# Four-stage block: additive attention, local attention, state-space scan, mixture of experts

A Trainium2 kernel in raw Bass, and a series of changes to it. Each change is traced through the code, then its result is given.

The kernel keeps a 128 by 2048 fp32 activation in SBUF and passes it through additive attention, local attention, a state-space scan and a set of experts. In `state_space`, chunks of 512 columns are projected on the tensor engine, convolved on the vector engine and activated on the scalar engine. `delta_in` then drains the `dpre_mm` and `bc_mm` banks, and the vector engine splits `bc` into three bf16 layers in `parts`. For each half of 1024 columns and each of 16 states, `spread` broadcasts rows of `parts` into banks 4 to 7, the scalar engine copies them out, the vector engine scans, the GPSIMD engine multiplies and `add` accumulates in banks 0 to 3. Every engine has its own instruction stream, and counting semaphores order each producer before its consumers.

## The inputs

The reference program's inputs, by name, type and shape:

~~~text
L0_attn_hidden_states: float32 [8, 256, 128]
L0_attn_Wq: float32 [128, 128]
L0_attn_bq: float32 [128]
L0_attn_Wqa: float32 [128, 16]
L0_attn_bqa: float32 [16]
L0_attn_Wk: float32 [128, 128]
L0_attn_bk: float32 [128]
L0_attn_Wka: float32 [128, 16]
L0_attn_bka: float32 [16]
L0_attn_Wt: float32 [128, 128]
L0_attn_bt: float32 [128]
L0_ffn_Wqkv: float32 [6, 128, 3072]
L0_ffn_q_scale: float32 [6, 64]
L0_ffn_k_scale: float32 [6, 64]
L0_ffn_Wo: float32 [6, 1024, 128]
L0_ffn_ln_g: float32 [6, 128]
L0_ffn_ln_b: float32 [6, 128]
L0_ffn_W1: float32 [6, 128, 682]
L0_ffn_b1: float32 [6, 682]
L0_ffn_W2: float32 [6, 341, 128]
L0_ffn_b2: float32 [6, 128]
L1_attn_W_left: float32 [256, 128]
L1_attn_conv_w: float32 [256, 1, 4]
L1_attn_conv_b: float32 [256]
L1_attn_W_delta: float32 [256, 256]
L1_attn_b_delta: float32 [256]
L1_attn_W_B: float32 [16, 256]
L1_attn_W_C: float32 [16, 256]
L1_attn_A_log: float32 [16]
L1_attn_W_right: float32 [256, 128]
L1_attn_ln_g: float32 [256]
L1_attn_ln_b: float32 [256]
L1_attn_W_out: float32 [128, 256]
L1_ffn_gate_w: float32 [128, 8]
L1_ffn_w1: float32 [8, 128, 512]
L1_ffn_w2: float32 [8, 512, 128]
~~~

## The kernel

This version passes the check below. Parts that the changes do not touch are left out, as marked.

~~~python
from contextlib import ExitStack
import numpy as np
import concourse.bass as bass
from concourse import mybir
F32 = mybir.dt.float32
ALU = mybir.AluOpType
ACT = mybir.ActivationFunctionType
AX = mybir.AxisListType
B, S, C = 8, 256, 128
T = B * S
CH = 512
NCH = T // CH
H0, DH0 = 16, 8
DEPTH, HEADS, DH, WIN = 6, 16, 64, 32
INNER = HEADS * DH
NP = HEADS // 2
UNIT = 512
NU = T // UNIT
DI = 341
FB = [(0, 128), (128, 128), (256, DI - 256)]
LN_EPS = 1e-5
NEG = -3.0e37
ONE_OVER_C = 1.0 / C
DN, DS = 256, 16
E8, CAP, HID = 8, 64, 512
ACT_SET = "natural_log_exp_and_others"
def view(buf, col, *pattern, p0=0, rows=128):
    a = buf[p0:p0 + rows, 0:1]
    return bass.AP(a.tensor, a.offset + col, [[a.ap[0][0], rows]] + [list(x) for x in pattern])
class Pool:
    def __init__(self, nc):
        self.nc, self.sems, self.mem, self.used = nc, ExitStack(), ExitStack(), []
    def __enter__(self):
        return self
    def __exit__(self, *e):
        self.mem.close()
        with self.nc.Block() as block:
            @block.sync
            def _(sp):
                for s in self.used:
                    sp.sem_clear(s)
        self.sems.close()
    def sb(self, name, cols, rows=128):
        return self.mem.enter_context(self.nc.sbuf_tensor(name, [rows, cols], F32))
    def banks(self, name):
        return [self.mem.enter_context(self.nc.psum_tensor(f"{name}{i}", [128, CH], F32)) for i in range(8)]
    def sem(self, name):
        self.used.append(self.sems.enter_context(self.nc.semaphore(name)))
        return self.used[-1]
class Chain:
    def __init__(self, eng, sem):
        self.eng, self.sem, self.n = eng, sem, 0
    def __call__(self, ins):
        ins.then_inc(self.sem, 1)
        self.n += 1
        self.eng.wait_ge(self.sem, self.n)
class Norm:
    def __init__(self, m, con, tag, scratch=None):
        self.mean, self.cen, self.sq, self.var, self.rs0, self.rs, self.out = con.norm_sems
        self.n = con.norms_before * NCH
        con.norms_before += 1
        self.c, self.q = scratch or (m.sb(f"{tag}_c", T), m.sb(f"{tag}_q", T))
    def tensor(self, pe, ones, banks, src, ready):
        for c in range(NCH):
            ready(c)
            pe.matmul(banks[c][:, :], ones[:, :], src[:, c * CH:(c + 1) * CH],
                      start=True, stop=True).then_inc(self.mean, 1)
        for c in range(NCH):
            pe.wait_ge(self.sq, self.n + c + 1)
            pe.matmul(banks[NCH + c][:, :], ones[:, :], self.q[:, c * CH:(c + 1) * CH],
                      start=True, stop=True).then_inc(self.var, 1)
    def vector_centre(self, dve, banks, src):
        for c in range(NCH):
            s = slice(c * CH, (c + 1) * CH)
            dve.wait_ge(self.mean, self.n + c + 1)
            dve.tensor_tensor(self.c[:, s], src[:, s], banks[c][:, :], ALU.subtract).then_inc(self.cen, 1)
    def scalar(self, act, banks, eps):
# ... lines 78 to 81 left out
        for c in range(NCH):
            s = slice(c * CH, (c + 1) * CH)
            act.wait_ge(self.var, self.n + c + 1)
            act.activation(self.q[:, s], banks[NCH + c][:, :], ACT.Ln, bias=eps).then_inc(self.rs0, 1)
            act.wait_ge(self.rs0, self.n + c + 1)
            act.activation(self.q[:, s], self.q[:, s], ACT.Exp, scale=-0.5).then_inc(self.rs, 1)
    def vector_scale(self, dve, dst, add_to=None, added=None):
        def add(c):
            s = slice(c * CH, (c + 1) * CH)
            dve.wait_ge(self.out, self.n + c + 1)
            dve.tensor_tensor(add_to[:, s], add_to[:, s], dst[:, s], ALU.add).then_inc(added, 1)
# ... lines 93 to 101 left out
def load(eng, sem, pairs):
    for to, of in pairs:
        eng.dma_start(to, of).then_inc(sem, 16)
    return 16 * len(pairs)
def additive_attention(nc, io, x, con):
    scale = 1.0 / float(np.sqrt(DH0))
    with Pool(nc) as m:
# ... lines 109 to 132 left out
        def _(sp):
            load(sp, s_load, pairs)
        @block.tensor
        def _(pe):
            pe.wait_ge(s_load, n_load)
            n1.tensor(pe, con.ones, bank, x, lambda c: None)
            for c in range(NCH):
                pe.wait_ge(n1.out, n1.n + c + 1)
                pe.matmul(bank[c][:, :], wq[:, :], h[:, c * CH:(c + 1) * CH], start=True, stop=True).then_inc(s_qmm, 1)
                pe.matmul(bank[4 + c][:, :], wk[:, :], h[:, c * CH:(c + 1) * CH], start=True, stop=True).then_inc(s_kmm, 1)
            for turn, (src, wgt, done) in enumerate(((q, wqa, s_q), (k, wka, s_mqk))):
                for c in range(NCH):
                    pe.wait_ge(done, c + 1 if turn == 0 else 2 * c + 2)
                    pe.matmul(bank[c][0:H0, :], wgt[:, :], src[:, c * CH:(c + 1) * CH],
                              start=True, stop=True).then_inc(s_score, 1)
                for c in range(NCH):
                    pe.wait_ge(s_exp, turn * B + 2 * c + 2)
# ... lines 150 to 152 left out
                    pe.matmul(bank[c][:, 0:2], con.head8[:, :], sm[:, 2 * c:2 * c + 2],
                              start=True, stop=True).then_inc(s_wide, 1)
            for c in range(NCH):
                pe.wait_ge(s_wv, 2 * c + 2)
                pe.matmul(bank[c][:, :], wt[:, :], h[:, c * CH:(c + 1) * CH], start=True, stop=True).then_inc(s_tmm, 1)
            pe.wait_ge(s_y, NCH)
            n2.tensor(pe, con.ones, bank, prod, lambda c: None)
        @block.scalar
        def _(act):
# ... lines 162 to 164 left out
            for c in range(NCH):
                act.wait_ge(s_qmm, c + 1)
                act.activation(q[:, c * CH:(c + 1) * CH], bank[c][:, :], ACT.Identity, bias=bias[:, 0:1]).then_inc(s_q, 1)
            for c in range(NCH):
                act.wait_ge(s_kmm, c + 1)
                act.activation(k[:, c * CH:(c + 1) * CH], bank[4 + c][:, :], ACT.Identity, bias=bias[:, 1:2]).then_inc(s_k, 1)
            for turn in range(2):
                for b in range(B):
                    if b % 2 == 0:
                        act.wait_ge(s_low, turn * NCH + b // 2 + 2)
                    act.activation(w[:, b * S:b * S + S], bank[b // 2][0:H0, (b % 2) * S:(b % 2) * S + S], ACT.Exp,
                                   scale=scale, bias=low[:, b:b + 1], accum_out=sm[:, b:b + 1]).then_inc(s_exp, 1)
            for b in range(B):
                if b % 2 == 0:
                    act.wait_ge(s_pooled, NCH + b // 2 + 1)
                act.activation(h[:, b * S:(b + 1) * S], q[:, b * S:(b + 1) * S], ACT.Copy,
                               scale=pool_k[:, b:b + 1]).then_inc(s_wv, 1)
            n2.scalar(act, bank, con.eps)
        @block.vector
        def _(dve):
            dve.wait_ge(s_load, n_load)
            n1.vector_centre(dve, bank, x)
            n1.vector_scale(dve, h)
            dve.tensor_scalar(sb[:, :], sbias[:, :], scale, None, ALU.mult).then_inc(s_low, 1)
            dve.wait_ge(s_low, 1)
            for turn, (src, pooled) in enumerate(((q, pool_q), (k, pool_k))):
# ... lines 191 to 224 left out
def need(eng, sem, value):
    if not isinstance(value, int) or value > 0:
        eng.wait_ge(sem, value)
# ... lines 228 to 235 left out
        def _(pe):
            n.tensor(pe, con.ones, banks, src, lambda c: None)
        @block.scalar
        def _(act):
            nc.scalar.preload_act_table_set(ACT_SET)
            n.scalar(act, banks, con.eps)
        @block.vector
        def _(dve):
            n.vector_centre(dve, banks, src)
            n.vector_scale(dve, dst, add_to, s_add)
def local_attention(nc, io, x, con):
    NI = DEPTH * NU
    LAST = NI - 1
    with Pool(nc) as m:
        y = m.sb("y_t", T)
        ps = m.mem.enter_context(nc.psum_tensor("f_ps", [128, 8 * CH], F32))
# ... lines 252 to 262 left out
        KOFF = UNIT + WIN
# ... lines 264 to 275 left out
        GBANK = (2, 0, 1)
# ... lines 277 to 293 left out
        def weights(sp, r, t):
# ... lines 295 to 304 left out
            need(sp, sem["w2_mm"], t)
            sp.dma_start(w2[:, :], io["f_w2"][r]).then_inc(sem["w2"], 16)
        def first_loads(sp):
            load(sp, sem["const"], consts)
            weights(sp, 0, 0)
# ... lines 310 to 313 left out
        def _(sp):
            with sp.Fori(1, DEPTH) as r:
                weights(sp, r, r * NU)
        @block.tensor
        def _(pe):
            def gather(sm_, value):
                if not isinstance(value, int) or value > 0:
                    pe.wait_ge(sm_, value)
                    pe.sem_inc(sem["seen"], 1)
            def values(i, q):
                need(pe, sem["xs"], i + 1)
                need(pe, sem[f"wv{q // 4}"], (i // NU) * 16 + 16)
                need(pe, sem["v"], i * 8 + q)
                if q == 7:
                    need(pe, sem["ln2"], i)
                if q == 0:
                    need(pe, sem["gelu"], i * 3 - 6 + 1 + G0)
                pe.matmul(bank(2), xs[:, 128 * (q % 4):128 * (q % 4) + 128], wv[:, CH * (q // 4):CH * (q // 4) + CH],
                          start=True, stop=True).then_inc(sem["v_mm"], 1)
            def project(i, j):
                need(pe, sem["xs"], i + 1)
                need(pe, sem[f"wqk{j // 4}"], (i // NU) * 32 + 32)
                if j == 0:
                    need(pe, sem["gelu"], i * 3 - 6 + 3 + G0)
                need(pe, sem["ln"], i * 8 + j)
                pe.matmul(bank(0), wq[:, 128 * j:128 * j + 128], xs[:, :], start=True, stop=True)
                pe.matmul(bank(1), wk[:, 128 * j:128 * j + 128], xs[:, :], start=True, stop=True).then_inc(sem["a_mm"], 1)
            def norms(i, j):
                need(pe, sem["sq"], i * 8 + j + 1)
                pe.matmul(bank(0), same_head[:, :], sq[:, 0:UNIT], start=True, stop=True)
                pe.matmul(bank(1), same_head[:, :], sq[:, UNIT:], start=True, stop=True).then_inc(sem["n_mm"], 1)
            def scores(i, j):
                gather(sem["qk"], i * 8 + j + 1)
# ... lines 347 to 355 left out
            def turn(i, j):
                need(pe, sem["p"], i * 8 + j + 1)
                need(pe, sem["ptz"], i * 8 + j)
                for t in range(4):
                    mm = pe.transpose(view(ps, 6 * CH + 128 * t, [1, 128]), s[j % 2][:, 128 * t:128 * t + 128], ident[:, :])
                mm.then_inc(sem["t_mm"], 1)
# ... lines 362 to 384 left out
            def mean(i):
                need(pe, sem["xs2"], i + 1)
                pe.matmul(bank(3), con.ones[:, :], xs2[:, :], start=True, stop=True).then_inc(sem["mean"], 1)
            def variance(i, run):
                need(pe, sem["sq2"], i + 1)
                if run:
                    need(pe, sem["v"], i * 8 + 8 + 7)
                pe.matmul(bank(2), con.ones[:, :], sq2[:, :], start=True, stop=True).then_inc(sem["var"], 1)
            def gate_mm(i, f):
                if f == 0:
                    need(pe, sem["xn"], i + 1)
                    need(pe, sem["w1"], (i // NU) * 16 + 16)
                f0, n = FB[f]
                pe.matmul(view(ps, GBANK[f] * CH, [1, CH], rows=n), w1[:, DI + f0:DI + f0 + n], xn[:, :],
                          start=True, stop=True).then_inc(sem["g_mm"], 1)
            def hid_mm(i, f):
                if f:
                    need(pe, sem["hid"], i * 3 + f + H0_)
                f0, n = FB[f]
                pe.matmul(view(ps, 3 * CH, [1, CH], rows=n), w1[:, f0:f0 + n], xn[:, :],
                          start=True, stop=True).then_inc(sem["h_mm"], 1)
            def w2_mm(i):
                need(pe, sem["w2"], (i // NU) * 16 + 16)
                need(pe, sem["hid"], i * 3 + 3 + H0_)
                for f, (f0, n) in enumerate(FB):
                    mm = pe.matmul(bank(3), w2[0:n, f * C:f * C + C], hid[0:n, f * UNIT:f * UNIT + UNIT],
                                   start=(f == 0), stop=(f == 2))
                mm.then_inc(sem["w2_mm"], 1)
# ... lines 413 to 460 left out
        def _(act):
# ... lines 462 to 470 left out
            def raw_copy(i, j):
                need(act, sem["a_mm"], i * 8 + j + 1)
                need(act, sem["shuf"], i * 8 + j)
                need(act, sem["straight"], i * 8 + j)
                act.activation(view(raw, 0, [UNIT, 2], [1, UNIT]), bank(0, 2), ACT.Copy).then_inc(sem["raw"], 1)
                need(act, sem["raw"], i * 8 + j + 1)
                need(act, sem["n_mm"], i * 8 + j)
                act.activation(sq[:, :], raw[:, :], ACT.Square).then_inc(sem["sq"], 1)
            def inverse_norm(i, j):
                need(act, sem["n_mm"], i * 8 + j + 1)
                need(act, sem["qk"], i * 8 + j)
                act.activation(view(rn, 0, [UNIT, 2], [1, UNIT]), bank(0, 2), ACT.Ln, scale=float(2.0 ** 20)).then_inc(sem["ln"], 1)
                need(act, sem["ln"], i * 8 + j + 1)
                act.activation(rn[:, :], rn[:, :], ACT.Exp, scale=-0.5, bias=con.lift).then_inc(sem["rn"], 1)
            def spread(i, j):
                need(act, sem["t_mm"], i * 8 + j + 1)
                need(act, sem["pv_mm"], i * 8 + j)
                act.activation(view(ptz, 32, [96, 8], [1, 32]), view(ps, 6 * CH + 32, [64, 8], [1, 32]), ACT.Copy)
                act.activation(view(ptz, 0, [96, 8], [1, 32]), view(ps, 6 * CH, [64, 8], [1, 32]), ACT.Copy,
                               scale=halves[:, 0:1])
                act.activation(view(ptz, 64, [96, 7], [1, 32]), view(ps, 6 * CH + 64, [64, 7], [1, 32]), ACT.Copy,
                               scale=halves[:, 1:2]).then_inc(sem["ptz"], 1)
            def out_copy(i, j):
                need(act, sem["pv_mm"], i * 8 + j + 1)
                if j == 0:
                    need(act, sem["wo_mm"], i)
                act.activation(o[:, UNIT * j:UNIT * j + UNIT], bank(7), ACT.Copy).then_inc(sem["o"], 1)
            def gelu(i, f):
                n = FB[f][1]
                need(act, sem["g_mm"], i * 3 + f + 1)
                act.activation(gate[0:n, f * UNIT:f * UNIT + UNIT], view(ps, GBANK[f] * CH, [1, CH], rows=n),
                               ACT.Gelu, bias=fcol[0:n, 5 + f:6 + f]).then_inc(sem["gelu"], 1)
            def slot(i, j, run, more, before):
                k = i - 1
# ... lines 505 to 520 left out
                if run:
                    need(act, sem["shift"], i * 8 + j + 1)
                    act.activation(s[j % 2][:, :], s[j % 2][:, :], ACT.Exp, scale=8.0).then_inc(sem["exp"], 1)
                if has and j != 5:
                    value_copy(u, a)
                if before and j == 5:
                    need(act, sem["scaled"], k + 1)
                    act.activation(xn[:, :], xn[:, :], ACT.Identity, scale=fcol[:, 0:1], bias=fcol[:, 1:2]).then_inc(sem["xn"], 1)
                if had2:
                    out_copy(u2, b2)
# ... lines 531 to 534 left out
                if before and j == 4:
                    need(act, sem["var"], k + 1)
                    act.activation(sq2[:, :], bank(2), ACT.Ln, bias=con.eps).then_inc(sem["ln2"], 1)
                    need(act, sem["ln2"], k + 1)
                    act.activation(sq2[:, :], sq2[:, :], ACT.Exp, scale=-0.5).then_inc(sem["rs2"], 1)
                if before and j == 5:
                    gelu(k, 0)
# ... lines 542 to 554 left out
            def slot(i, j, run, more, before):
                has, u, a = (run, i, j + 2) if j < 6 else (more, i + 1, j - 6)
                if has:
                    straight(u, a)
            iterations(pool, slot)
        @block.vector
        def _(dve):
            def shift_in(to, unit, done):
                dve.tensor_scalar(to[0:64, :], y[0:64, bass.ds(unit * UNIT, UNIT)], 1.0, None, ALU.mult)
                for b in range(2):
                    mm = dve.tensor_scalar(to[64:128, b * S + 1:b * S + S], y[64:128, bass.ds(unit * UNIT + b * S, S - 1)],
                                           1.0, None, ALU.mult)
                mm.then_inc(done, 1)
# ... lines 568 to 584 left out
            def normalise(i, j):
                need(dve, sem["rot"], i * 8 + j + 1)
                need(dve, sem["rn"], i * 8 + j + 1)
                dve.scalar_tensor_tensor(out=view(qk[j % 2], 0, [KOFF, 2], [1, UNIT]), in0=view(rn, 0, [UNIT, 2], [1, UNIT]),
                                         scalar=1e12, in1=view(rot, 0, [UNIT, 2], [1, UNIT]),
                                         op0=ALU.min, op1=ALU.mult).then_inc(sem["qk"], 1)
# ... lines 591 to 610 left out
            def hidden(i, f):
                n = FB[f][1]
                need(dve, sem["h_mm"], i * 3 + f + 1)
                need(dve, sem["gelu"], i * 3 + f + 1 + G0)
                dve.scalar_tensor_tensor(out=hid[0:n, f * UNIT:f * UNIT + UNIT], in0=view(ps, 3 * CH, [1, CH], rows=n),
                                         scalar=fcol[0:n, 2 + f:3 + f], in1=gate[0:n, f * UNIT:f * UNIT + UNIT],
                                         op0=ALU.add, op1=ALU.mult).then_inc(sem["hid"], 1)
            def slot(i, j, run, more, before):
# ... lines 619 to 643 left out
                if before and j == 3:
                    need(dve, sem["gelu"], k * 3 + G0)
                    dve.tensor_scalar(fcol[:, :], cols[:, bass.ds((k // NU) * 13 + 4, 9)], 1.0, None, ALU.mult).then_inc(sem["fcol"], 1)
                    need(dve, sem["mean"], k + 1)
                    need(dve, sem["xs2"], k + 1)
# ... lines 649 to 675 left out
def state_space(nc, io, x, con):
    BF16 = mybir.dt.bfloat16
    K = DN // 128
    with Pool(nc) as m:
        ps = m.mem.enter_context(nc.psum_tensor("s_ps", [128, 8 * CH], F32))
# ... lines 681 to 688 left out
        parts = m.mem.enter_context(nc.sbuf_tensor("s_parts", [96, T], BF16))
        bc_part = m.mem.enter_context(nc.sbuf_tensor("s_bcpart", [32, T], BF16))
        pick = m.mem.enter_context(nc.sbuf_tensor("s_pick", [96, 2 * DS * C], BF16))
# ... lines 692 to 709 left out
        H = T // 2
        @block.tensor
        def _(pe):
            pe.wait_ge(sem["load"], n_load)
            for c in range(NCH):
                for k in range(K):
                    if c >= 2:
                        pe.wait_ge(sem["left"], 2 * (c - 2) + k + 1)
                    pe.matmul(bank(2 * (c % 2) + k), wl[:, 128 * k:128 * k + 128], z[:, c * CH:c * CH + CH],
                              start=True, stop=True).then_inc(sem["left_mm"], 1)
                for k in range(K):
                    if c:
                        pe.wait_ge(sem["gate"], 2 * (c - 1) + k + 1)
                    pe.matmul(bank(4 + k), wr[:, 128 * k:128 * k + 128], z[:, c * CH:c * CH + CH],
                              start=True, stop=True).then_inc(sem["right_mm"], 1)
            for c in range(NCH):
                pe.wait_ge(sem["xl"], 2 * c + 2)
                for k in range(K):
                    if c >= 2:
                        pe.wait_ge(sem["dpre"], 2 * (c - 2) + k + 1)
                    else:
                        pe.wait_ge(sem["left"], 2 * (c + 2) + k + 1)
                    for r in range(K):
                        mm = pe.matmul(bank(2 * (c % 2) + k), wd[:, r * DN + 128 * k:r * DN + 128 * k + 128],
                                       xl[:, part(r, c)], start=(r == 0), stop=(r == K - 1))
                    mm.then_inc(sem["dpre_mm"], 1)
                if c >= 2:
                    pe.wait_ge(sem["bc"], c - 1)
                for r in range(K):
                    mm = pe.matmul(bank(6 + c % 2, rows=32), wbc[:, 32 * r:32 * r + 32], xl[:, part(r, c)],
                                   start=(r == 0), stop=(r == K - 1))
                mm.then_inc(sem["bc_mm"], 1)
            pe.wait_ge(sem["split"], 6 * NCH)
            pe.wait_ge(sem["pick"], 1)
            pe.wait_ge(sem["dpre"], 2 * NCH)
            pe.wait_ge(sem["bc"], NCH)
            pe.wait_ge(sem["gate"], 2 * NCH)
            def spread(h, n):
                g = h * DS + n
                for half, used, done in ((0, "b_in", "b_mm"), (1, "c_in", "c_mm")):
                    pe.wait_ge(sem[used], g + D1)
                    for c in range(2):
                        mm = pe.matmul(bank(4 + 2 * half + c), pick[:, bass.ds((n + half * DS) * C, C)],
                                       parts[:, h * H + c * CH:h * H + c * CH + CH], start=True, stop=True)
                    mm.then_inc(sem[done], 1)
            def add(h, n, par, first=False):
                g = h * DS + n
                for k in range(K):
                    pe.wait_ge(sem["prod"], g * K + k + 1 + D0)
                    for c in range(2):
                        mm = pe.matmul(bank(2 * k + c), ident[:, :], prod[par][k][:, c * CH:c * CH + CH],
                                       start=first, stop=True, skip_group_check=True)
                    mm.then_inc(sem["acc"], 1)
            for h in range(2):
                for n in range(4):
                    spread(h, n)
                    if n == 2 and h:
                        pe.wait_ge(sem["gated"], K)
                    if n >= 2:
                        add(h, n - 2, n % 2, first=(n == 2))
                with pe.Fori(2, DS // 2) as n2:
                    for par in range(2):
                        spread(h, n2 * 2 + par)
                        add(h, n2 * 2 + (par - 2), par)
                add(h, DS - 2, 0)
                add(h, DS - 1, 1)
            pe.wait_ge(sem["b_in"], 2 * DS + D1 - 1)
            for c in range(NCH):
                pe.wait_ge(sem["gated"], 2 * K)
                for k in range(K):
                    mm = pe.matmul(bank(c), ones2[:, :], ysum[:, part(k, c)], start=(k == 0), stop=(k == K - 1))
                mm.then_inc(sem["mean"], 1)
            for c in range(NCH):
                pe.wait_ge(sem["sq"], K * (c + 1))
                for k in range(K):
                    mm = pe.matmul(bank(4 + c), ones2[:, :], squares[:, part(k, c)], start=(k == 0), stop=(k == K - 1))
                mm.then_inc(sem["var"], 1)
            for c in range(NCH):
                pe.wait_ge(sem["aff"], K * (c + 1))
                for k in range(K):
                    mm = pe.matmul(bank(c), wo[:, C * k:C * k + C], ysum[:, part(k, c)], start=(k == 0), stop=(k == K - 1))
                mm.then_inc(sem["o_mm"], 1)
        @block.scalar
        def _(act):
            def silu_xl(c):
                for k in range(K):
                    act.wait_ge(sem["conv"], 8 * c + 4 * k + 4)
                    act.activation(xl[:, part(k, c)], delta[:, part(k, c)], ACT.Silu).then_inc(sem["xl"], 1)
            def delta_in(c):
                for k in range(K):
                    act.wait_ge(sem["dpre_mm"], 2 * c + k + 1)
                    act.activation(delta[:, part(k, c)], bank(2 * (c % 2) + k), ACT.Identity,
                                   bias=cols[:, 8 * k + 5:8 * k + 6]).then_inc(sem["dpre"], 1)
                act.wait_ge(sem["bc_mm"], c + 1)
                act.activation(bc[:, c * CH:c * CH + CH], bank(6 + c % 2, rows=32), ACT.Copy).then_inc(sem["bc"], 1)
                for k in range(K):
                    act.wait_ge(sem["dpre"], 2 * c + k + 1)
                    act.activation(left[:, part(k, c)], delta[:, part(k, c)], ACT.Abs).then_inc(sem["dabs"], 1)
            act.wait_ge(sem["load"], n_load)
            for c in range(NCH):
                for k in range(K):
                    act.wait_ge(sem["left_mm"], 2 * c + k + 1)
                    act.activation(left[:, part(k, c)], bank(2 * (c % 2) + k), ACT.Copy).then_inc(sem["left"], 1)
                for k in range(K):
                    act.wait_ge(sem["right_mm"], 2 * c + k + 1)
                    act.activation(gate[:, part(k, c)], bank(4 + k), ACT.Silu).then_inc(sem["gate"], 1)
            for c in range(NCH):
                silu_xl(c)
                if c:
                    delta_in(c - 1)
            delta_in(NCH - 1)
            nc.scalar.preload_act_table_set(ACT_SET)
            act.activation(ae[:, :], alog[:, :], ACT.Abs).then_inc(sem["a0"], 1)
            act.wait_ge(sem["a0"], 1)
            act.activation(ae[:, :], ae[:, :], ACT.Exp, scale=-1.0).then_inc(sem["a1"], 1)
            act.wait_ge(sem["a1"], 1)
            act.activation(al[:, :], ae[:, :], ACT.Ln, bias=1.0).then_inc(sem["a2"], 1)
            def soft(h):
                for k in range(K):
                    a = slice(k * T + h * H, k * T + h * H + H)
                    act.wait_ge(sem["dabs"], 4 * h + 4)
                    act.activation(left[:, a], left[:, a], ACT.Exp, scale=-1.0).then_inc(sem["dexp"], 1)
                    act.wait_ge(sem["dexp"], h * K + k + 1)
                    act.activation(left[:, a], left[:, a], ACT.Ln, bias=1.0).then_inc(sem["dlog"], 1)
            soft(0)
            act.wait_ge(sem["a_in"], 3)
            act.wait_ge(sem["zero"], 1)
            nc.scalar.preload_act_table_set(ACT_SET)
            def copy(of, mm, used, to, done, g):
                act.wait_ge(sem[mm], g + 1)
                act.wait_ge(sem[used], g * K - K + D0)
                act.activation(view(to, 0, [1, H]), view(ps, of * CH, [1, H]), ACT.Copy).then_inc(sem[done], 1)
            def step(h, n, par):
                g = h * DS + n
                copy(4, "b_mm", "drive", bs[par], "b_in", g)
                for k in range(K):
                    act.wait_ge(sem["scan"], g * K + k - 2 * K + 1 + D0)
                    act.sem_inc(sem["seen"], 1)
                    act.activation(view(decay[par][k], 1, [S, B // 2], [1, S - 1]),
                                   view(delta, k * T + h * H + 1, [S, B // 2], [1, S - 1]),
                                   ACT.Exp, scale=aneg[:, bass.ds(n, 1)]).then_inc(sem["decay"], 1)
                copy(6, "c_mm", "prod", cs[par], "c_in", g)
            for h in range(2):
                if h:
                    soft(h)
                act.wait_ge(sem["fin"], K * (h + 1))
                with act.Fori(0, DS // 2) as n2:
                    step(h, n2 * 2, 0)
                    step(h, n2 * 2 + 1, 1)
            for c in range(NCH):
                for k in range(K):
                    act.wait_ge(sem["cen"], K * c + k + 1)
                    act.activation(squares[:, part(k, c)], ysum[:, part(k, c)], ACT.Square).then_inc(sem["sq"], 1)
            for c in range(NCH):
                a = slice(c * CH, c * CH + CH)
                act.wait_ge(sem["var"], c + 1)
                act.activation(z[:, a], bank(4 + c), ACT.Ln, bias=con.eps).then_inc(sem["lv"], 1)
                act.wait_ge(sem["lv"], c + 1)
                act.activation(z[:, a], z[:, a], ACT.Exp, scale=-0.5).then_inc(sem["rstd"], 1)
            for c in range(NCH):
                for k in range(K):
                    act.wait_ge(sem["nrm"], K * c + k + 1)
                    act.activation(ysum[:, part(k, c)], ysum[:, part(k, c)], ACT.Identity, scale=cols[:, 8 * k + 6:8 * k + 7],
                                   bias=cols[:, 8 * k + 7:8 * k + 8]).then_inc(sem["aff"], 1)
            for c in range(NCH):
                act.wait_ge(sem["o_mm"], c + 1)
                act.activation(z[:, c * CH:c * CH + CH], bank(c), ACT.Copy).then_inc(sem["o"], 1)
        @block.gpsimd
        def _(pool):
            for par in range(2):
                for k in range(K):
                    zero = pool.memset(view(decay[par][k], 0, [S, B // 2], [1, 1]), 0.0)
            zero.then_inc(sem["zero"], 1)
            pool.wait_ge(sem["load"], n_load)
            pool.tensor_copy(pick[:, :], dx[0:96, :]).then_inc(sem["pick"], 1)
            def step(h, n, par):
                g = h * DS + n
                for k in range(K):
                    pool.wait_ge(sem["scan"], g * K + k + 1 + D0)
                    pool.wait_ge(sem["c_in"], g + 1 + D1)
                    pool.wait_ge(sem["acc"], g * K + k - 2 * K + 1 + D0)
                    pool.tensor_tensor(prod[par][k][:, :], st[par][k][:, :], cs[par][:, :], ALU.mult).then_inc(sem["prod"], 1)
# ... lines 892 to 896 left out
        def _(dve):
# ... lines 898 to 902 left out
            for c in range(NCH):
                for k in range(K):
                    tap = lambda t: cols[:, 8 * k + t:8 * k + t + 1]
                    at, n = k * T + c * CH, 8 * c + 4 * k
                    dve.wait_ge(sem["left"], 2 * c + k + 1)
                    dve.tensor_scalar(delta[:, part(k, c)], left[:, part(k, c)], tap(3), tap(4), ALU.mult,
                                      ALU.add).then_inc(sem["conv"], 1)
                    for s in range(1, 4):
                        dve.wait_ge(sem["conv"], n + s)
                        dve.scalar_tensor_tensor(out=view(delta, at + s, [S, 2], [1, S - s]),
                                                 in0=view(left, at, [S, 2], [1, S - s]), scalar=tap(3 - s),
                                                 in1=view(delta, at + s, [S, 2], [1, S - s]),
                                                 op0=ALU.mult, op1=ALU.add).then_inc(sem["conv"], 1)
            for c in range(NCH):
                a, n = slice(c * CH, c * CH + CH), 6 * c
                dve.wait_ge(sem["bc"], c + 1)
                dve.tensor_copy(parts[0:32, a], bc[:, a]).then_inc(sem["split"], 1)
                dve.wait_ge(sem["split"], n + 1)
                dve.tensor_tensor(res[:, a], bc[:, a], parts[0:32, a], ALU.subtract).then_inc(sem["split"], 1)
                dve.wait_ge(sem["split"], n + 2)
                dve.tensor_copy(bc_part[:, a], res[:, a]).then_inc(sem["split"], 1)
                dve.wait_ge(sem["split"], n + 3)
                dve.tensor_tensor(bc[:, a], res[:, a], bc_part[:, a], ALU.subtract).then_inc(sem["split"], 1)
                dve.tensor_copy(parts[32:64, a], bc_part[:, a]).then_inc(sem["split"], 1)
                dve.wait_ge(sem["split"], n + 4)
                dve.tensor_copy(parts[64:96, a], bc[:, a]).then_inc(sem["split"], 1)
            dve.wait_ge(sem["a2"], 1)
            dve.tensor_scalar(aneg[:, :], alog[:, :], 0.0, None, ALU.max).then_inc(sem["a_in"], 1)
            dve.wait_ge(sem["a_in"], 1)
            dve.tensor_tensor(aneg[:, :], aneg[:, :], al[:, :], ALU.add).then_inc(sem["a_in"], 1)
            dve.wait_ge(sem["a_in"], 2)
            dve.tensor_scalar(aneg[:, :], aneg[:, :], -1.0, None, ALU.mult).then_inc(sem["a_in"], 1)
            dve.wait_ge(sem["pick"], 1)
            def drives(h):
                for k in range(K):
                    a, n = slice(k * T + h * H, k * T + h * H + H), h * K + k
                    dve.wait_ge(sem["dlog"], n + 1)
                    dve.scalar_tensor_tensor(out=delta[:, a], in0=delta[:, a], scalar=0.0, in1=left[:, a],
                                             op0=ALU.max, op1=ALU.add).then_inc(sem["dx"], 1)
                    dve.wait_ge(sem["dx"], 3 * n + 1)
                    dve.tensor_scalar(delta[:, a], delta[:, a], 1e-4, 10.0, ALU.max, ALU.min).then_inc(sem["dx"], 1)
                    dve.wait_ge(sem["dx"], 3 * n + 2)
                    dve.sem_inc(sem["fin"], 1)
                    dve.tensor_tensor(dx[:, a], delta[:, a], xl[:, a], ALU.mult).then_inc(sem["dx"], 1)
                dve.wait_ge(sem["dx"], 3 * K * (h + 1))
            drives(0)
            def step(h, n, par):
                g = h * DS + n
                for k in range(K):
                    dve.wait_ge(sem["b_in"], g + 1 + D1)
                    dve.wait_ge(sem["prod"], g * K + k - 2 * K + 1 + D0)
                    dve.tensor_tensor(st[par][k][:, :], dx[:, k * T + h * H:k * T + h * H + H], bs[par][:, :],
                                      ALU.mult).then_inc(sem["drive"], 1)
                for k in range(K):
                    dve.wait_ge(sem["drive"], g * K + k + 1 + D0)
                    dve.wait_ge(sem["decay"], g * K + k + 1)
                    dve.tensor_tensor_scan(st[par][k][:, :], decay[par][k][:, :], st[par][k][:, :], 0.0, ALU.mult,
                                           ALU.add).then_inc(sem["scan"], 1)
            for h in range(2):
                with dve.Fori(0, DS // 2) as n2:
                    step(h, n2 * 2, 0)
                    step(h, n2 * 2 + 1, 1)
                if h == 0:
                    drives(1)
                for k in range(K):
                    a = slice(k * T + h * H, k * T + h * H + H)
                    dve.wait_ge(sem["acc"], (h + 1) * DS * K - K + k + 1 + D0)
                    dve.tensor_tensor(ysum[:, a], gate[:, a], view(ps, 2 * k * CH, [1, H]), ALU.mult).then_inc(sem["gated"], 1)
            for c in range(NCH):
                dve.wait_ge(sem["mean"], c + 1)
                for k in range(K):
                    dve.tensor_tensor(ysum[:, part(k, c)], ysum[:, part(k, c)], bank(c), ALU.subtract).then_inc(sem["cen"], 1)
            for c in range(NCH):
                dve.wait_ge(sem["rstd"], c + 1)
                for k in range(K):
                    dve.wait_ge(sem["sq"], K * c + k + 1)
                    dve.tensor_tensor(ysum[:, part(k, c)], ysum[:, part(k, c)], z[:, c * CH:c * CH + CH], ALU.mult).then_inc(sem["nrm"], 1)
        body.close()
        norm_block(nc, m, "s_ln2", con, ps, z, dx[:, 0:T], add_to=x, scratch=(left, xl))
def experts(nc, io, x, con):
    BE, HB = B * E8, HID // 128
    with Pool(nc) as m:
        ps = m.mem.enter_context(nc.psum_tensor("e_ps", [128, 8 * CH], F32))
# ... lines 986 to 1004 left out
        def weights(sp, e, b):
            sp.dma_start(w1[b][:, :], io["e_w1"][e]).then_inc(w_s[b], 16)
            sp.dma_start(w2[b][:, :], io["e_w2"][e]).then_inc(w_s[b], 16)
        def first_loads(sp):
            load(sp, load_s, loads)
            for b in range(2):
                weights(sp, b, b)
# ... lines 1012 to 1015 left out
        def _(sp):
            with sp.Fori(1, E8 // 2) as g:
                for b in range(2):
                    sp.wait_ge(sem["y_mm"], 2 * g + b + 1)
                    weights(sp, 2 * g + b, b)
        @block.tensor
        def _(pe):
# ... lines 1023 to 1065 left out
                if g < 3:
                    gather(g + 1)
                turn(g)
            pe.wait_ge(sem["back"], 16)
            pe.wait_ge(sem["xin"], B)
            with pe.Fori(0, E8 // 2) as g:
                for b in range(2):
                    pe.wait_ge(w_s[b], (g + 1) * 32)
                    for k in range(HB):
                        pe.wait_ge(sem["h"], (g * 2 + b) * HB + k + 1)
                        pe.matmul(bank(k), w1[b][:, 128 * k:128 * k + 128], xin[:, bass.ds((g * 2 + b) * CH, CH)],
                                  start=True, stop=True).then_inc(sem["h_mm"], 1)
                    pe.wait_ge(sem["h"], (g * 2 + b + 1) * HB + HB)
                    pe.wait_ge(sem["y"], g * 2 + b + 1)
                    for q in range(4):
                        for k in range(HB):
                            mm = pe.matmul(bank(4 + b, 128, 128 * q), h[b][:, k * CH + 128 * q:k * CH + 128 * q + 128],
                                           w2[b][:, 128 * k:128 * k + 128], start=(k == 0), stop=(k == HB - 1))
                    mm.then_inc(sem["y_mm"], 1)
            pe.wait_ge(sem["y"], E8 + 2)
            for b in range(B):
                for p in range(E8 // 2):
                    at = p * 1024 + (b % 2) * CH + (b // 2) * 128
                    mm = pe.matmul(bank(b // 2, S, (b % 2) * S), yout[:, at:at + 128],
                                   back[:, (b * 4 + p) * S:(b * 4 + p) * S + S], start=(p == 0), stop=(p == 3))
                if b % 2:
                    mm.then_inc(sem["out_mm"], 1)
        @block.scalar
        def _(act):
            act.wait_ge(sem["sub"], 1)
# ... lines 1096 to 1099 left out
            def back_copy(g):
                for q in range(4):
                    act.wait_ge(sem["turn_mm"], 4 * g + q + 1)
                    act.activation(back[:, (g * E8 + 2 * q) * S:(g * E8 + 2 * q + 2) * S], bank(2 + q),
                                   ACT.Copy).then_inc(sem["back"], 1)
# ... lines 1105 to 1112 left out
            with act.Fori(0, E8 // 2) as g:
                for b in range(2):
                    for k in range(HB):
                        act.wait_ge(sem["h_mm"], (g * 2 + b) * HB + k + 1)
                        act.wait_ge(sem["y_mm"], g * 2 + b + 1)
                        act.activation(h[b][:, k * CH:k * CH + CH], bank(k), ACT.Gelu).then_inc(sem["h"], 1)
# ... lines 1119 to 1184 left out
class Constants:
    def __init__(self, nc, ctx, io):
        self.norm_sems = [ctx.enter_context(nc.semaphore(f"norm_{x}")) for x in
                          ("mean", "centred", "squared", "var", "logvar", "rstd", "normed")]
        self.norms_before = 0
        def sb(name, cols, rows=128):
            return ctx.enter_context(nc.sbuf_tensor(name, [rows, cols], F32))
# ... lines 1192 to 1198 left out
def sandwich(nc, io, out, stages=4, first=1):
    with ExitStack() as sems, ExitStack() as ctx:
        x = ctx.enter_context(nc.sbuf_tensor("x_t", [128, T], F32))
        con = Constants(nc, ctx, io)
        landed = sems.enter_context(nc.semaphore("landed"))
        with nc.Block() as block:
            @block.sync
            def _(sp):
                pairs = [(x[:, c * CH:(c + 1) * CH], io["x"][:, c * CH:(c + 1) * CH]) for c in range(NCH)]
                sp.wait_ge(landed, load(sp, landed, pairs + con.loads))
# ... lines 1209 to 1216 left out
        store = sems.enter_context(nc.semaphore("store"))
        with nc.Block() as block:
            @block.sync
            def _(sp):
                for c in range(NCH):
                    sp.dma_start(out[:, c * CH:(c + 1) * CH], x[:, c * CH:(c + 1) * CH]).then_inc(store, 16)
                sp.wait_ge(store, 16 * NCH)
def dim_order():
    q, r = np.divmod(np.arange(DH), 32)
    order = np.where(r < 16, 16 * q + r, 32 + 16 * q + r - 16)
    return order, (order + 32) % 64
def constants():
# ... lines 1229 to 1243 left out
    for name, t in (("k_cos", np.cos(freqs)), ("k_sin", np.sin(freqs) * sign)):
        qk = np.concatenate([(t * xscale).T[order], (t * (f(1.0) / xscale)).T[order]], 1)
        k[name] = np.ascontiguousarray(np.tile(qk, (2, 1)).astype(f))
# ... lines 1247 to 1253 left out
    pick = np.tile(np.eye(2 * DS, dtype=f)[:, :, None], (3, 1, C)).reshape(6 * DS, 2 * DS * C)
    k["k_pick"] = pick
    k["k_iota"] = np.tile(np.arange(CAP, dtype=f), (C, 1))
# ... lines 1257 to 1261 left out
    def col(a):
        return np.ascontiguousarray(np.asarray(a).reshape(-1, 1))
# ... lines 1264 to 1289 left out
    def rows(w):
        w = np.asarray(w)
        return np.ascontiguousarray(w.reshape(-1, 128, w.shape[1]).transpose(1, 0, 2).reshape(128, -1))
# ... lines 1293 to 1302 left out
def kernel(**inputs):
# ... lines 1304 to 1307 left out
    io = {n: nc.dram_tensor("in_" + n, a.shape, mybir.dt.from_np(a.dtype), kind="ExternalInput").ap() for n, a in arrays.items()}
    out = nc.dram_tensor("out_x", (C, T), F32, kind="ExternalOutput").ap()
# ... lines 1310 to 1313 left out
~~~

## The check

Each version is built for the chip and then run in the instruction-level simulator with its race detector on. The run must end, and the outputs must be finite and agree with the reference within bounds. A version can fail by a data race (a PSUM bank conflict among them), a semaphore race, a deadlock, NaN or inf, wrong values, a read of memory that it has not written, or a refusal by the build. The simulator fills memory that was never written with NaN and refuses most reads of bytes that still belong to an earlier tile.

## Change 1, to the kernel above

~~~diff
--- before.py
+++ after.py
@@ -739,7 +739,6 @@
                     mm = pe.matmul(bank(6 + c % 2, rows=32), wbc[:, 32 * r:32 * r + 32], xl[:, part(r, c)],
                                    start=(r == 0), stop=(r == K - 1))
                 mm.then_inc(sem["bc_mm"], 1)
-            pe.wait_ge(sem["split"], 6 * NCH)
             pe.wait_ge(sem["pick"], 1)
             pe.wait_ge(sem["dpre"], 2 * NCH)
             pe.wait_ge(sem["bc"], NCH)
@@ -815,9 +814,8 @@
                     act.activation(gate[:, part(k, c)], bank(4 + k), ACT.Silu).then_inc(sem["gate"], 1)
             for c in range(NCH):
                 silu_xl(c)
-                if c:
+                if c in (1, 2):
                     delta_in(c - 1)
-            delta_in(NCH - 1)
             nc.scalar.preload_act_table_set(ACT_SET)
             act.activation(ae[:, :], alog[:, :], ACT.Abs).then_inc(sem["a0"], 1)
             act.wait_ge(sem["a0"], 1)
@@ -832,6 +830,8 @@
                     act.wait_ge(sem["dexp"], h * K + k + 1)
                     act.activation(left[:, a], left[:, a], ACT.Ln, bias=1.0).then_inc(sem["dlog"], 1)
             soft(0)
+            delta_in(2)
+            delta_in(3)
             act.wait_ge(sem["a_in"], 3)
             act.wait_ge(sem["zero"], 1)
             nc.scalar.preload_act_table_set(ACT_SET)
@@ -860,6 +860,11 @@
                 for k in range(K):
                     act.wait_ge(sem["cen"], K * c + k + 1)
                     act.activation(squares[:, part(k, c)], ysum[:, part(k, c)], ACT.Square).then_inc(sem["sq"], 1)
+            def affine(c):
+                for k in range(K):
+                    act.wait_ge(sem["nrm"], K * c + k + 1)
+                    act.activation(ysum[:, part(k, c)], ysum[:, part(k, c)], ACT.Identity, scale=cols[:, 8 * k + 6:8 * k + 7],
+                                   bias=cols[:, 8 * k + 7:8 * k + 8]).then_inc(sem["aff"], 1)
             for c in range(NCH):
                 a = slice(c * CH, c * CH + CH)
                 act.wait_ge(sem["var"], c + 1)
~~~

The change removes the tensor engine's wait on `split`, runs `delta_in(2)` and `delta_in(3)` after `soft(0)` instead of before it, and defines `affine` beside the existing loop. Two things are to be checked: whether all of `parts` that `spread` reads is ordered after the vector engine's writes, and whether `soft(0)` has the `dabs` counts it awaits from `delta_in(0)` and `delta_in(1)`.

The vector loop writes rows 0:32, 32:64 and 64:96 of `parts`. `spread(0, 0)` reads all 96 rows in columns 0 to 1023. With the `split` wait gone, the waits before it are `pick` from the GPSIMD engine, `dpre`, `bc` and `gate` from the scalar engine, and `b_in` at `g + D1`. The last must be met before any `step` copy, since `copy` for `g` = 0 itself awaits `b_mm` from this spread.

Up to the end of `delta_in(3)`, the scalar engine's last wait on the vector engine is `conv` in `silu_xl`. `a_in`, which follows the split loop, is awaited only later. The Trainium skill, "Trainium Architecture — The Big Picture", states that engines synchronize only through semaphores. Nothing therefore orders the matmul's read after `dve.tensor_copy(parts[0:32, a], bc[:, a])`.

`delta_in(0)` and `delta_in(1)` run at `c` = 1 and 2 and add 2 to `dabs` each. The total of 4 is what `4 * h + 4` asks at `h` = 0, so that place holds. The unordered read of `parts` is a data race.

Verdict: it fails with a data race.

Result: the version failed with a data race.

~~~text
RaceCondition: Single-core race (core 0)
READ(s_parts) without proper synchronization with prior op WRITE(s_parts) which is DVE instruction #2314, but this READ is only synchronized with DVE instructions through #2313.
Prior Instruction I-5489 : DVE TensorCopy wait:S[s_bc]>=1 out=[dt.bfloat16@s_parts_set:[[2048, 32], [1, 512]]] in=[dt.float32@s_bc_set:[[2048, 32], [1, 512]]]  update:S[s_split]++1
Current Instruction I-4712 :  PE Matmult wait:S[s_b_in]>=2 out=[dt.float32@s_ps_set+2048:[[4096, 128], [1, 512]]] in=[dt.bfloat16@s_parts_set:[[2048, 96], [1, 512]], dt.bfloat16@s_pick_set:[[4096, 96], [1, 128]]] start_tensor_calc=True stop_tensor_calc=True tile_size=(128, 128) tile_position=(0, 0) 
~~~

## Change 2, to the kernel above

This one passes the check and is taken as given; some later changes start from it.

~~~diff
--- before.py
+++ after.py
@@ -827,7 +827,7 @@
             def soft(h):
                 for k in range(K):
                     a = slice(k * T + h * H, k * T + h * H + H)
-                    act.wait_ge(sem["dabs"], 4 * h + 4)
+                    act.wait_ge(sem["dabs"], 2 * K * (h + 1))
                     act.activation(left[:, a], left[:, a], ACT.Exp, scale=-1.0).then_inc(sem["dexp"], 1)
                     act.wait_ge(sem["dexp"], h * K + k + 1)
                     act.activation(left[:, a], left[:, a], ACT.Ln, bias=1.0).then_inc(sem["dlog"], 1)
~~~

## Change 3, to the kernel above

~~~diff
--- before.py
+++ after.py
@@ -832,6 +832,8 @@
                     act.wait_ge(sem["dexp"], h * K + k + 1)
                     act.activation(left[:, a], left[:, a], ACT.Ln, bias=1.0).then_inc(sem["dlog"], 1)
             soft(0)
+            delta_in(2)
+            delta_in(3)
             act.wait_ge(sem["a_in"], 3)
             act.wait_ge(sem["zero"], 1)
             nc.scalar.preload_act_table_set(ACT_SET)
@@ -860,6 +862,11 @@
                 for k in range(K):
                     act.wait_ge(sem["cen"], K * c + k + 1)
                     act.activation(squares[:, part(k, c)], ysum[:, part(k, c)], ACT.Square).then_inc(sem["sq"], 1)
+            def affine(c):
+                for k in range(K):
+                    act.wait_ge(sem["nrm"], K * c + k + 1)
+                    act.activation(ysum[:, part(k, c)], ysum[:, part(k, c)], ACT.Identity, scale=cols[:, 8 * k + 6:8 * k + 7],
+                                   bias=cols[:, 8 * k + 7:8 * k + 8]).then_inc(sem["aff"], 1)
             for c in range(NCH):
                 a = slice(c * CH, c * CH + CH)
                 act.wait_ge(sem["var"], c + 1)
~~~

The change adds calls to `delta_in(2)` and `delta_in(3)` after `soft(0)`, keeping the earlier `delta_in` calls, and defines `affine` beside the existing loop. Two things are to be checked: whether the banks that the added calls read still hold the `dpre_mm` and `bc_mm` results, unshared with `spread`, and whether `bc`, `delta` and `left` may be written then without disturbing their readers.

For chunks 2 and 3, `delta_in` reads banks 0 to 3 through `bank(2 * (c % 2) + k)` and banks 6 and 7 through `bank(6 + c % 2, rows=32)`. `spread` writes banks 4 to 7. `add` writes banks 0 to 3, but needs `prod`, hence a `c_in` from a `step` copy behind the added calls, so those four still hold their results.

Banks 6 and 7 are shared. The earlier calls bring `bc` to 4 and `dpre` to 8, so once `split` is 24 and `pick` is 1 the tensor engine may write bank 6 in `spread(0, 0)`. Before its bank 6 read, the added `delta_in(2)` awaits only `dpre_mm` at 5 and 6 and `bc_mm` at 3, all met long before. The Trainium skill, "PSUM — Partial Sum Buffer", says the hardware does not arbitrate two engines on one bank and quadrant. This read and write conflict.

`delta` and `left` are written in half 1, while `soft(0)` and `drives(0)` use half 0. `bc` is a second fault: the same copy overwrites columns that the split loop rewrites, without awaiting `split`. Its bank read precedes that write, so the conflict comes first.

Verdict: it fails with a data race.

Result: the version failed with a data race.

~~~text
PsumBankConflict: PSUM bank conflict (core 0): Activation READ(s_ps) and the earlier PE WRITE(s_ps) both use PSUM bank 6, partitions 0-31, and nothing orders them: the earlier instruction is PE instruction #11519 and engine Activation is only synchronized with PE instructions through #11516. Two engines may not access one 2048-byte PSUM bank within the same 32-partition quadrant at the same time, reads included and whether or not their bytes overlap (here partitions 0-127 on PE and 0-31 on Activation): the bank is one single-ported RAM per partition and the hardware does not arbitrate. On trn2 the NEFF runs to completion and NRT reports TRAINIUM_NC_ERROR_TYPE_PSUM_COLLISION (NRT_EXEC_COMPLETED_WITH_ERR, code 1004), a colliding read can return corrupted data and a colliding Activation or DVE write is mostly dropped; measured for every pairing of a PE write, an Activation read or write and a DVE read or write in one block, clean across quadrants and across banks. Order the two with a semaphore wait, or put them on different banks. (neuron-cc's scheduler fences such pairs, in a pass concourse does not run; Tile serializes the accesses to each PSUM bank.)
[cut]
~~~

## Change 4, on top of change 2

~~~diff
--- before.py
+++ after.py
@@ -739,7 +739,6 @@
                     mm = pe.matmul(bank(6 + c % 2, rows=32), wbc[:, 32 * r:32 * r + 32], xl[:, part(r, c)],
                                    start=(r == 0), stop=(r == K - 1))
                 mm.then_inc(sem["bc_mm"], 1)
-            pe.wait_ge(sem["split"], 6 * NCH)
             pe.wait_ge(sem["pick"], 1)
             pe.wait_ge(sem["dpre"], 2 * NCH)
             pe.wait_ge(sem["bc"], NCH)
@@ -761,6 +760,7 @@
                                        start=first, stop=True, skip_group_check=True)
                     mm.then_inc(sem["acc"], 1)
             for h in range(2):
+                pe.wait_ge(sem["split"], 12 * (h + 1))
                 for n in range(4):
                     spread(h, n)
                     if n == 2 and h:
@@ -815,9 +815,8 @@
                     act.activation(gate[:, part(k, c)], bank(4 + k), ACT.Silu).then_inc(sem["gate"], 1)
             for c in range(NCH):
                 silu_xl(c)
-                if c:
+                if c in (1, 2):
                     delta_in(c - 1)
-            delta_in(NCH - 1)
             nc.scalar.preload_act_table_set(ACT_SET)
             act.activation(ae[:, :], alog[:, :], ACT.Abs).then_inc(sem["a0"], 1)
             act.wait_ge(sem["a0"], 1)
@@ -832,6 +831,8 @@
                     act.wait_ge(sem["dexp"], h * K + k + 1)
                     act.activation(left[:, a], left[:, a], ACT.Ln, bias=1.0).then_inc(sem["dlog"], 1)
             soft(0)
+            delta_in(2)
+            delta_in(3)
             act.wait_ge(sem["a_in"], 3)
             act.wait_ge(sem["zero"], 1)
             nc.scalar.preload_act_table_set(ACT_SET)
@@ -860,17 +861,20 @@
                 for k in range(K):
                     act.wait_ge(sem["cen"], K * c + k + 1)
                     act.activation(squares[:, part(k, c)], ysum[:, part(k, c)], ACT.Square).then_inc(sem["sq"], 1)
+            def affine(c):
+                for k in range(K):
+                    act.wait_ge(sem["nrm"], K * c + k + 1)
+                    act.activation(ysum[:, part(k, c)], ysum[:, part(k, c)], ACT.Identity, scale=cols[:, 8 * k + 6:8 * k + 7],
+                                   bias=cols[:, 8 * k + 7:8 * k + 8]).then_inc(sem["aff"], 1)
             for c in range(NCH):
                 a = slice(c * CH, c * CH + CH)
                 act.wait_ge(sem["var"], c + 1)
                 act.activation(z[:, a], bank(4 + c), ACT.Ln, bias=con.eps).then_inc(sem["lv"], 1)
                 act.wait_ge(sem["lv"], c + 1)
                 act.activation(z[:, a], z[:, a], ACT.Exp, scale=-0.5).then_inc(sem["rstd"], 1)
-            for c in range(NCH):
-                for k in range(K):
-                    act.wait_ge(sem["nrm"], K * c + k + 1)
-                    act.activation(ysum[:, part(k, c)], ysum[:, part(k, c)], ACT.Identity, scale=cols[:, 8 * k + 6:8 * k + 7],
-                                   bias=cols[:, 8 * k + 7:8 * k + 8]).then_inc(sem["aff"], 1)
+                if c:
+                    affine(c - 1)
+            affine(NCH - 1)
             for c in range(NCH):
                 act.wait_ge(sem["o_mm"], c + 1)
                 act.activation(z[:, c * CH:c * CH + CH], bank(c), ACT.Copy).then_inc(sem["o"], 1)
@@ -913,7 +917,7 @@
                                                  in0=view(left, at, [S, 2], [1, S - s]), scalar=tap(3 - s),
                                                  in1=view(delta, at + s, [S, 2], [1, S - s]),
                                                  op0=ALU.mult, op1=ALU.add).then_inc(sem["conv"], 1)
-            for c in range(NCH):
+            def split(c):
                 a, n = slice(c * CH, c * CH + CH), 6 * c
                 dve.wait_ge(sem["bc"], c + 1)
                 dve.tensor_copy(parts[0:32, a], bc[:, a]).then_inc(sem["split"], 1)
@@ -926,6 +930,8 @@
                 dve.tensor_copy(parts[32:64, a], bc_part[:, a]).then_inc(sem["split"], 1)
                 dve.wait_ge(sem["split"], n + 4)
                 dve.tensor_copy(parts[64:96, a], bc[:, a]).then_inc(sem["split"], 1)
+            split(0)
+            split(1)
             dve.wait_ge(sem["a2"], 1)
             dve.tensor_scalar(aneg[:, :], alog[:, :], 0.0, None, ALU.max).then_inc(sem["a_in"], 1)
             dve.wait_ge(sem["a_in"], 1)
@@ -963,6 +969,8 @@
                     step(h, n2 * 2, 0)
                     step(h, n2 * 2 + 1, 1)
                 if h == 0:
+                    split(2)
+                    split(3)
                     drives(1)
                 for k in range(K):
                     a = slice(k * T + h * H, k * T + h * H + H)
@@ -1075,12 +1083,13 @@
                         pe.wait_ge(sem["h"], (g * 2 + b) * HB + k + 1)
                         pe.matmul(bank(k), w1[b][:, 128 * k:128 * k + 128], xin[:, bass.ds((g * 2 + b) * CH, CH)],
                                   start=True, stop=True).then_inc(sem["h_mm"], 1)
-                    pe.wait_ge(sem["h"], (g * 2 + b + 1) * HB + HB)
                     pe.wait_ge(sem["y"], g * 2 + b + 1)
-                    for q in range(4):
-                        for k in range(HB):
+                    for k in range(HB):
+                        pe.wait_ge(sem["h"], (g * 2 + b + 1) * HB + k + 1)
+                        for q in range(4):
                             mm = pe.matmul(bank(4 + b, 128, 128 * q), h[b][:, k * CH + 128 * q:k * CH + 128 * q + 128],
-                                           w2[b][:, 128 * k:128 * k + 128], start=(k == 0), stop=(k == HB - 1))
+                                           w2[b][:, 128 * k:128 * k + 128], start=(k == 0), stop=(k == HB - 1),
+                                           skip_group_check=True)
                     mm.then_inc(sem["y_mm"], 1)
             pe.wait_ge(sem["y"], E8 + 2)
             for b in range(B):
~~~

The change splits `delta_in`, `split` and the `split` wait by halves, interleaves `affine` with `rstd`, and makes `k` the outer loop of the second matmul in `experts`. Two things are to be checked: whether `split(2)` and `split(3)` fill `parts` before `spread(1, n)` reads it, and whether each 128-column slice of `bank(4 + b)` sums all `HB` products.

Each `split(c)` adds 6. `split(0)` and `split(1)` give the 12 awaited at `h` = 0; `split(2)` and `split(3)`, called after the first `dve.Fori`, give the 24 awaited at `h` = 1. They await `bc` at 3 and 4, which `delta_in(2)` and `delta_in(3)` supply before the scalar engine's own loops. `spread(1, n)` reads columns 1024 to 2047, exactly chunks 2 and 3, so this place holds.

`HB` is 4, and the four slices `bank(4 + b, 128, 128 * q)` share one bank. With `k` outer, `k` = 0 issues four matmuls with `start` set in a row. The Trainium skill, "PSUM — Partial Sum Buffer", states that the first matmul of a group clears the written bits of the whole bank in its quadrants and sets only its own columns. After `q` = 3, only slice 3 has bits set.

At `k` = 1, slices 0, 1 and 2 find clear bits and overwrite their `k` = 0 product; slice 3 adds. The steps `k` = 2 and 3 add everywhere. Three slices of four end with three products instead of four, so `experts` produces wrong values.

Verdict: it gives wrong values.

Result: the version gave wrong values.

~~~text
output 0 (8, 256, 128): relative error 1.531e-01 (under 2e-2 is asked for); farthest at (3, 205, 102): -1.9941833019256592 for 0.2761176824569702
~~~

## Change 5, on top of change 2

~~~diff
--- before.py
+++ after.py
@@ -739,7 +739,6 @@
                     mm = pe.matmul(bank(6 + c % 2, rows=32), wbc[:, 32 * r:32 * r + 32], xl[:, part(r, c)],
                                    start=(r == 0), stop=(r == K - 1))
                 mm.then_inc(sem["bc_mm"], 1)
-            pe.wait_ge(sem["split"], 6 * NCH)
             pe.wait_ge(sem["pick"], 1)
             pe.wait_ge(sem["dpre"], 2 * NCH)
             pe.wait_ge(sem["bc"], NCH)
@@ -761,6 +760,7 @@
                                        start=first, stop=True, skip_group_check=True)
                     mm.then_inc(sem["acc"], 1)
             for h in range(2):
+                pe.wait_ge(sem["split"], 12 * (h + 1))
                 for n in range(4):
                     spread(h, n)
                     if n == 2 and h:
@@ -815,9 +815,8 @@
                     act.activation(gate[:, part(k, c)], bank(4 + k), ACT.Silu).then_inc(sem["gate"], 1)
             for c in range(NCH):
                 silu_xl(c)
-                if c:
+                if c in (1, 2):
                     delta_in(c - 1)
-            delta_in(NCH - 1)
             nc.scalar.preload_act_table_set(ACT_SET)
             act.activation(ae[:, :], alog[:, :], ACT.Abs).then_inc(sem["a0"], 1)
             act.wait_ge(sem["a0"], 1)
@@ -832,6 +831,8 @@
                     act.wait_ge(sem["dexp"], h * K + k + 1)
                     act.activation(left[:, a], left[:, a], ACT.Ln, bias=1.0).then_inc(sem["dlog"], 1)
             soft(0)
+            delta_in(2)
+            delta_in(3)
             act.wait_ge(sem["a_in"], 3)
             act.wait_ge(sem["zero"], 1)
             nc.scalar.preload_act_table_set(ACT_SET)
@@ -860,17 +861,20 @@
                 for k in range(K):
                     act.wait_ge(sem["cen"], K * c + k + 1)
                     act.activation(squares[:, part(k, c)], ysum[:, part(k, c)], ACT.Square).then_inc(sem["sq"], 1)
+            def affine(c):
+                for k in range(K):
+                    act.wait_ge(sem["nrm"], K * c + k + 1)
+                    act.activation(ysum[:, part(k, c)], ysum[:, part(k, c)], ACT.Identity, scale=cols[:, 8 * k + 6:8 * k + 7],
+                                   bias=cols[:, 8 * k + 7:8 * k + 8]).then_inc(sem["aff"], 1)
             for c in range(NCH):
                 a = slice(c * CH, c * CH + CH)
                 act.wait_ge(sem["var"], c + 1)
                 act.activation(z[:, a], bank(4 + c), ACT.Ln, bias=con.eps).then_inc(sem["lv"], 1)
                 act.wait_ge(sem["lv"], c + 1)
                 act.activation(z[:, a], z[:, a], ACT.Exp, scale=-0.5).then_inc(sem["rstd"], 1)
-            for c in range(NCH):
-                for k in range(K):
-                    act.wait_ge(sem["nrm"], K * c + k + 1)
-                    act.activation(ysum[:, part(k, c)], ysum[:, part(k, c)], ACT.Identity, scale=cols[:, 8 * k + 6:8 * k + 7],
-                                   bias=cols[:, 8 * k + 7:8 * k + 8]).then_inc(sem["aff"], 1)
+                if c:
+                    affine(c - 1)
+            affine(NCH - 1)
             for c in range(NCH):
                 act.wait_ge(sem["o_mm"], c + 1)
                 act.activation(z[:, c * CH:c * CH + CH], bank(c), ACT.Copy).then_inc(sem["o"], 1)
@@ -913,7 +917,7 @@
                                                  in0=view(left, at, [S, 2], [1, S - s]), scalar=tap(3 - s),
                                                  in1=view(delta, at + s, [S, 2], [1, S - s]),
                                                  op0=ALU.mult, op1=ALU.add).then_inc(sem["conv"], 1)
-            for c in range(NCH):
+            def split(c):
                 a, n = slice(c * CH, c * CH + CH), 6 * c
                 dve.wait_ge(sem["bc"], c + 1)
                 dve.tensor_copy(parts[0:32, a], bc[:, a]).then_inc(sem["split"], 1)
@@ -926,6 +930,8 @@
                 dve.tensor_copy(parts[32:64, a], bc_part[:, a]).then_inc(sem["split"], 1)
                 dve.wait_ge(sem["split"], n + 4)
                 dve.tensor_copy(parts[64:96, a], bc[:, a]).then_inc(sem["split"], 1)
+            split(0)
+            split(1)
             dve.wait_ge(sem["a2"], 1)
             dve.tensor_scalar(aneg[:, :], alog[:, :], 0.0, None, ALU.max).then_inc(sem["a_in"], 1)
             dve.wait_ge(sem["a_in"], 1)
~~~

The change waits on `split` per half, runs `delta_in(2)` and `delta_in(3)` after `soft(0)`, interleaves `affine` with `rstd`, and makes the split loop a function called for chunks 0 and 1. Two things are to be checked: whether `split` reaches `12 * (h + 1)` for both values of `h`, and whether `soft(0)` touches only chunks of `left` that `delta_in` has finished.

The vector stream calls `split(0)` and `split(1)`, six increments each, so `split` reaches 12. No call handles chunks 2 and 3; the `if h == 0:` block holds only `drives(1)`. The tensor engine's wait asks for 12 at `h` = 0 and passes. At `h` = 1 it asks for 24, which no instruction can supply.

`soft(0)` covers chunks 0 and 1 of `left` for each `k`. `delta_in(0)` and `delta_in(1)` run at `c` = 1 and 2 and bring `dabs` to 4, equal to `2 * K * (h + 1)`. Both chunks have their `Abs` results, so this place holds.

In the first half, 16 spreads bring `b_mm` to 16; then the tensor engine parks. The scalar engine passes `soft(1)` with `dabs` at 8 and the wait after it with `fin` at 4, then its copy for `g` = 16 awaits `b_mm` at 17, behind the parked wait. The vector engine's `step` for `g` = 16 awaits the `b_in` of that copy. The GPSIMD engine awaits that step's `scan`. All four are stuck.

Verdict: it deadlocks.

Result: the version deadlocked.

~~~text
DeadlockException: Deadlock detected!
simulate(): machine quiescent with 5 timeline(s) still parked — deadlock:
  The program has branches, so an instruction said to be still to come may never run.
  Core 0: PE is stuck at I-4844 (EventSemaphore, just before kernel.py:751): s_split (Sem198) is 12 and must be >= 24. Everything found on this core that adds to it has run; DVE I-5511 (TensorCopy, kernel.py:932) is the last in program order.
  Core 0: DVE is stuck at I-6784 (FusedRegOps, just before kernel.py:960): s_b_in (Sem208) is 18 and must be >= 19. ACT I-5205 (Activation, kernel.py:842) would add 1, but comes 1 instruction after I-6772, where ACT is stuck; 1 more instruction would add to it.
[cut]
~~~

## Change 6, to the kernel above

~~~diff
--- before.py
+++ after.py
@@ -815,9 +815,8 @@
                     act.activation(gate[:, part(k, c)], bank(4 + k), ACT.Silu).then_inc(sem["gate"], 1)
             for c in range(NCH):
                 silu_xl(c)
-                if c:
+                if c in (1, 2):
                     delta_in(c - 1)
-            delta_in(NCH - 1)
             nc.scalar.preload_act_table_set(ACT_SET)
             act.activation(ae[:, :], alog[:, :], ACT.Abs).then_inc(sem["a0"], 1)
             act.wait_ge(sem["a0"], 1)
~~~

The change restricts the scalar engine's in-loop `delta_in` calls to `c` equal to 1 or 2 and deletes the `delta_in(NCH - 1)` call after the loop. Two things are to be checked: whether `dabs` reaches the count that each `soft(h)` awaits, and whether `bc` and `dpre` reach the counts that the tensor and vector engines await.

One `delta_in(c)` adds 2 to `dpre`, 1 to `bc` and 2 to `dabs`. The loop now calls it for chunks 0 and 1 only, and the call after the loop is gone. The totals are `dpre` 4, `bc` 2 and `dabs` 4. `soft(0)` awaits 4 and passes; `soft(1)` awaits 8, which cannot come.

The vector engine's split loop awaits `bc` at `c + 1`. Chunks 0 and 1 run and bring `split` to 12. Chunk 2 awaits 3 against 2, and no remaining scalar instruction adds to `bc`, so the vector engine parks.

The tensor engine's projection loop asks at most `dpre` 4 and `bc` 2, so it finishes. It then parks at `pe.wait_ge(sem["split"], 6 * NCH)`, 12 against 24, ahead of its equally unmeetable waits for `dpre` 8 and `bc` 4. The scalar engine passes `soft(0)` and awaits `a_in` at 3, whose increments follow the split loop. The GPSIMD engine awaits `scan`, later still on the vector engine. The kernel stops before `soft(1)` is reached.

Verdict: it deadlocks.

Result: the version deadlocked.

~~~text
DeadlockException: Deadlock detected!
simulate(): machine quiescent with 17 timeline(s) still parked — deadlock:
  core 0 I-4710: parked on SemWait { wait: SyncWait { sync_type: semaphore, id: 198, ant_name: Some("s_split"), wait_mode: sem_ge_imm, wait_value: Some(24), wait_reg: None }, receive_overhead_ns: 12 }
  core 0 I-5098: parked on SemWait { wait: SyncWait { sync_type: semaphore, id: 199, ant_name: Some("s_a_in"), wait_mode: sem_ge_imm, wait_value: Some(3), wait_reg: None }, receive_overhead_ns: 4 }
  core 0 I-5305: parked on SemWait { wait: SyncWait { sync_type: semaphore, id: 212, ant_name: Some("s_scan"), wait_mode: sem_ge_reg, wait_value: None, wait_reg: Some("Pool_tmp_5301") }, receive_overhead_ns: 8 }
[cut]
~~~
